# A change to a kernel

A Trainium2 kernel in raw Bass. Each change is traced through the code before it is run; then its result is given, and at the end why.

## The inputs

From the reference program:

~~~python
kernel_name = 'mk_gnn_preln_d4_gnn_r32_6ed1b3'
~~~

The reference program's inputs, by name, type and shape:

~~~text
x: float32 [3125, 128]
src: int32 [50000]
dst: int32 [50000]
edge_attr_128: float32 [50000, 128]
edge_attr_16: float32 [50000, 16]
edge_attr_4: float32 [50000, 4]
L0_gnn_W: float32 [4, 128, 32]
L0_gnn_att_src: float32 [4, 32]
L0_gnn_att_dst: float32 [4, 32]
L0_gnn_bias: float32 [4, 32]
L0_gnn_gamma: float32 [128]
L0_gnn_beta: float32 [128]
L1_gnn_We: float32 [128, 128]
L1_gnn_be: float32 [128]
L1_gnn_W1: float32 [256, 128]
L1_gnn_b1: float32 [128]
L1_gnn_W2: float32 [128, 128]
L1_gnn_b2: float32 [128]
L2_gnn_t_emb: float32 [512]
L2_gnn_c1_w1: float32 [260, 128]
L2_gnn_c1_b1: float32 [128]
L2_gnn_c1_g: float32 [128]
L2_gnn_c1_bt: float32 [128]
L2_gnn_c1_w2: float32 [128, 128]
L2_gnn_c1_b2: float32 [128]
L2_gnn_c2_w1: float32 [260, 128]
L2_gnn_c2_b1: float32 [128]
L2_gnn_c2_g: float32 [128]
L2_gnn_c2_bt: float32 [128]
L2_gnn_c2_w2: float32 [128, 128]
L2_gnn_c2_b2: float32 [128]
L2_gnn_tm_w: float32 [512, 128]
L2_gnn_tm_b: float32 [128]
L2_gnn_n1_g: float32 [128]
L2_gnn_n1_b: float32 [128]
L2_gnn_n2_g: float32 [128]
L2_gnn_n2_b: float32 [128]
L2_gnn_qw: float32 [128, 128]
L2_gnn_qb: float32 [128]
L2_gnn_kw: float32 [128, 128]
L2_gnn_kb: float32 [128]
L2_gnn_vw: float32 [128, 128]
L2_gnn_vb: float32 [128]
L2_gnn_ew: float32 [4, 8]
L2_gnn_eb: float32 [8]
L2_gnn_ow: float32 [128, 128]
L2_gnn_ob: float32 [128]
L2_gnn_an_g: float32 [128]
L2_gnn_an_b: float32 [128]
L3_gnn_W: float32 [128, 128]
L3_gnn_edge_w: float32 [16, 128]
L3_gnn_b: float32 [128]
~~~

## The kernel

This version passes the check below. Parts that the changes do not touch are left out, as marked.

~~~python
import concourse.bass as bass
from concourse import mybir
from contextlib import ExitStack
F32 = mybir.dt.float32
I32 = mybir.dt.int32
U8 = mybir.dt.uint8
ALU = mybir.AluOpType
ACT = mybir.ActivationFunctionType
AX = mybir.AxisListType
N = 3125
E = 50000
D = 128
P = 128
BN = 32
NBUK = -(-N // BN)
TILES = -(-N // P)
NP = TILES * P
NB = NP // BN
EP = 125
# ... lines 20 to 26 stand in the diff
MGROUPS = NB // GB
MSLOTS = NB * CAPS
MW = MG * P
OVER = MSLOTS * P
SLOTS_MIN = (E - CAP + NBUK * (P - 1)) // P
TRIPS = -(-SLOTS_MIN // (RING * GS))
GROUPS = TRIPS * RING
SLOTS = GROUPS * GS
REC = 152
META = 24
TR = 96
CH = 400
NCH = NP // CH
BF16 = mybir.dt.bfloat16
BIG = 1.0e30
EPS = 1e-5
class Chain:
    def __init__(self, eng, sem, base=0):
        self.eng, self.sem, self.base, self.k = eng, sem, base, 0
    def __call__(self, ins):
        self.k += 1
        ins.then_inc(self.sem, 1)
        self.eng.wait_ge(self.sem, self.base + self.k)
class Build:
    def __init__(self, nc, ctx):
        self.nc, self.ctx, self.n = nc, ctx, 0
    def name(self, s):
        self.n += 1
        return f"{s}_{self.n}"
    def sb(self, s, shape, dt=F32, ctx=None):
        return (ctx or self.ctx).enter_context(self.nc.sbuf_tensor(self.name(s), shape, dt))
    def ps(self, s, shape, ctx, dt=F32):
        return ctx.enter_context(self.nc.psum_tensor(self.name(s), shape, dt))
    def sem(self, s):
        self.sems.append(self.nc.alloc_semaphore(self.name(s)))
        return self.sems[-1]
    def dram(self, s, shape, dt=F32):
        return self.nc.dram_tensor(self.name(s), shape, dt, kind="Internal").ap()
def phase(f):
    def run(nc, B, *args, **kw):
        B.sems = []
        f(nc, B, *args, **kw)
        nc.clear_and_free_semaphores(B.sems)
# ... lines 70 to 86 left out
def span(n, size):
    return slice(n * size, (n + 1) * size) if isinstance(n, int) else bass.ds(n * size, size)
def at(start, size):
    return slice(start, start + size) if isinstance(start, int) else bass.ds(start, size)
# ... lines 91 to 98 left out
def constants(nc, B, A, K):
# ... lines 100 to 114 left out
    K.spread = {4: B.sb("spread4", [TR, P], BF16), 8: B.sb("spread8", [TR, 2 * P], BF16)}
# ... lines 116 to 132 left out
    with ExitStack() as ph:
        att = B.sb("att", [P, 2, D], ctx=ph)
        prod = B.sb("prod", [P, 2, D], ctx=ph)
# ... lines 136 to 209 left out
        def _(ve):
# ... lines 211 to 229 left out
            for heads, t in ((4, sp4), (8, sp8)):
                link(nc.vector.tensor_copy(K.spread[heads][:, :], t[:, :, :].rearrange("p h n -> p (h n)")))
            ve.wait_ge(s_w, loads[0])
            w0 = K.w0[:, 0:D]
            for j in range(2):
                link(nc.vector.tensor_tensor(prod[:, j, :], w0, att[:, j, :], ALU.mult))
                link(nc.vector.tensor_reduce(K.w0[:, D + 4 * j:D + 4 * j + 4],
                                             prod[:, j, :].rearrange("p (h f) -> p h f", h=4),
                                             AX.X, ALU.add))
            for t, rows in [(K.ca[0], D), (K.ca[1], D), (K.cb[0], D), (K.cb[1], D),
                            (K.cs[0], TR), (K.cs[1], TR)]:
                t3 = t[:, :].rearrange("p (g k) -> p g k", g=8)
                link(nc.vector.tensor_reduce(gm[0:rows, 0, :], t3, AX.X, ALU.add))
                link(nc.vector.tensor_scalar(gm[0:rows, 1, :], gm[0:rows, 0, :], 1.0 / 16, None, ALU.mult))
                link(nc.vector.tensor_tensor(t3, t3, bc(gm[0:rows, 1, :].unsqueeze(2), [rows, 8, 16]),
# ... lines 245 to 259 left out
def rank_edges(nc, B, A, K):
# ... lines 261 to 270 left out
    with ExitStack() as ph:
# ... lines 272 to 310 left out
        def _(po):
# ... lines 312 to 316 left out
            po.sem_inc(s_add, 1)
# ... lines 318 to 323 left out
        def _(ve):
# ... lines 325 to 333 left out
            nc.vector.tensor_reduce(cnt[:, :], mask[:, :, :], AX.X, ALU.add).then_inc(s_cnt, 1)
# ... lines 335 to 346 left out
            for k in range(4):
                link(nc.vector.tensor_scalar(cmp[:, :], ends[:, :], K.slotid[:, k:k + 1], None, ALU.is_le))
                link(nc.vector.tensor_reduce(sb_f[:, k:k + 1], cmp[:, :], AX.X, ALU.add))
# ... lines 350 to 391 left out
def scatter_records(nc, B, A, K):
    W = 8
# ... lines 394 to 399 left out
    with ExitStack() as ph:
# ... lines 401 to 407 left out
        attr = A["edge_attr_128"].rearrange("(p j) d -> p j d", p=EP)
        @block.sync
        def _(sp):
# ... lines 411 to 413 left out
            with sp.Fori(0, STEPS // 2) as i:
                for g in range(2):
                    sp.wait_ge(s_free, i * 2 + g + 1)
                    sp.dma_start(stage[:, g, :, 0:D], attr[:, bass.ds(i * (2 * W) + g * W, W), :]).then_inc(s_attr[g], 16)
        @block.gpsimd
        def _(po):
            with po.Fori(0, STEPS // 2) as i:
                for g in range(2):
                    po.wait_ge(s_attr[g], i * 16 + 16)
                    po.wait_ge(s_stage, i * 2 + g + 1)
                    po.sem_inc(s_go, 1)
# ... lines 425 to 438 left out
        def _(ve):
# ... lines 440 to 446 left out
            ve.sem_inc(s_free, 2)
            with ve.Fori(0, STEPS // 2) as i:
                for g in range(2):
                    ve.wait_ge(s_done[g], i * (16 * W) + 16 * W)
                    ve.sem_inc(s_free, 1)
@phase
def make_operands(nc, B, A, K, reg):
    G, ng = reg.slots, reg.groups
# ... lines 455 to 460 left out
    with ExitStack() as ph:
# ... lines 462 to 497 left out
        def _(ac):
            with guard(ac):
                ac.sem_inc(s_row, 1)
# ... lines 501 to 511 left out
        def _(ve):
            with guard(ve):
                nc.vector.memset(T[:, :, :], 0.0).then_inc(s_z, 1)
                ve.wait_ge(s_z, 1)
                ve.sem_inc(s_free, 2)
                ve.sem_inc(s_t, 1)
                with ve.Fori(0, ng // 2) as i:
                    for g in range(2):
# ... lines 520 to 534 left out
                        ve.sem_inc(s_free, 1)
@phase
def load_x(nc, B, A, K):
    s_in, s_z, s_tr, s_cp = B.sem("x_loaded"), B.sem("x_padded"), B.sem("x_transposed"), B.sem("x_copied")
    with ExitStack() as ph:
        xn = B.sb("xn", [P, TILES, D], F32, ph)
        ps = [B.ps("ps", [P, P], ph) for _ in range(2)]
# ... lines 542 to 556 left out
        def _(ve):
            nc.vector.memset(xn[:, full, :], 0.0).then_inc(s_z, 1)
            for t in range(TILES):
                ve.wait_ge(s_tr, t + 1)
                nc.vector.tensor_copy(K.X[:, t * P:(t + 1) * P], ps[t % 2][:, :]).then_inc(s_cp, 1)
@phase
def norm_nodes(nc, B, A, K):
    s_tr, s_xc, s_v, s_sd = B.sem("x_transposed"), B.sem("x_copied"), B.sem("stat_chain"), B.sem("deviations")
    s_sq, s_h, s_hb, s_hc = B.sem("roots"), B.sem("normed"), B.sem("h_transposed"), B.sem("h_copied")
    with ExitStack() as ph:
# ... lines 567 to 575 left out
        def _(pe):
            for t in range(TILES):
                if t >= 2:
                    pe.wait_ge(s_xc, t - 1)
                nc.tensor.transpose(psx[t % 2][:, :], K.X[:, t * P:(t + 1) * P], K.ident[:, :]).then_inc(s_tr, 1)
# ... lines 581 to 611 left out
def project_nodes(nc, B, K, pairs, width, table, row=None, scale=1.0):
# ... lines 613 to 615 left out
        ps = [B.ps("ps", [P, 512], ph) for _ in range(2)]
# ... lines 617 to 648 left out
def feature_product(nc, B, K, pairs, consume, steps, act=None):
    s_mm, s_v = B.sem("chunk_product"), B.sem("chunk_chain")
    with ExitStack() as ph:
        ps = [B.ps("ps", [P, 512], ph) for _ in range(2)]
# ... lines 653 to 670 left out
def group_norm(nc, B, K, X, gamma, beta, func, Y):
    s_mm, s_c, s_sq = B.sem("group_mean"), B.sem("centred"), B.sem("squared")
    s_var, s_rt, s_v, s_n, s_y = B.sem("group_var"), B.sem("root"), B.sem("norm_chain"), B.sem("normed"), B.sem("written")
    with ExitStack() as ph:
        sq = B.sb("sq", [P, 2, CH], F32, ph)
        rs = B.sb("rs", [P, 2, CH], F32, ph)
        ps = [B.ps("ps", [P, 512], ph) for _ in range(2)]
# ... lines 678 to 680 left out
        def _(pe):
            for c in range(NCH):
# ... lines 683 to 685 left out
                nc.tensor.matmul(ps[c % 2][:, 0:CH], K.gmean[:, :], X[:, sl], start=True, stop=True).then_inc(s_mm, 1)
# ... lines 687 to 689 left out
        def _(ac):
            for c in range(NCH):
                sl = slice(c * CH, (c + 1) * CH)
                ac.wait_ge(s_c, c + 1)
                nc.scalar.activation(sq[:, c % 2, :], X[:, sl], ACT.Square).then_inc(s_sq, 1)
                ac.wait_ge(s_v, 3 * c + 1)
                nc.scalar.activation(rs[:, c % 2, :], rs[:, c % 2, :], ACT.Sqrt).then_inc(s_rt, 1)
            for c in range(NCH):
                sl = slice(c * CH, (c + 1) * CH)
                ac.wait_ge(s_v, 3 * c + 3)
                nc.scalar.activation(Y[:, sl], X[:, sl], func, bias=beta[:, :], scale=gamma[:, :]).then_inc(s_y, 1)
        @block.vector
        def _(ve):
            link = Chain(ve, s_v)
            for c in range(NCH):
                sl = slice(c * CH, (c + 1) * CH)
                ve.wait_ge(s_mm, c + 1)
                nc.vector.tensor_tensor(X[:, sl], X[:, sl], ps[c % 2][:, 0:CH], ALU.subtract).then_inc(s_c, 1)
# ... lines 708 to 711 left out
                link(nc.vector.tensor_tensor(X[:, sl], X[:, sl], rs[:, c % 2, :], ALU.mult))
# ... lines 713 to 747 left out
def overflow_pass(nc, B, K, kind, gather=None, gw=0, linear=None, lw=0, store=None, tab=None, tw=0, ts=0,
              static=None, gcol=None, btcol=None, MX=None, heads=0, LG=None):
    uses_T = kind not in ("sum", "attr")
    is_max = kind in ("gatmax", "logits")
    NS = 2 if kind in ("gat", "attr", "attn") else 1
    HG = heads // 4 if heads else 0
    W = gw or lw
# ... lines 755 to 763 left out
    with ExitStack() as ph:
        rows = B.sb("rows", [P, RING, GS, W], F32, ph)
        idx = B.sb("idx", [P, RING, GS], I32, ph) if gw else None
        T = B.sb("T", [TR, RING, GS * P], F32, ph) if uses_T else None
        lg = B.sb("lg", [P, RING, GS, 8], F32, ph) if kind == "attn" else None
# ... lines 769 to 774 left out
        mx = B.sb("mx", [P, 2, GS], F32, ph)
        pe1 = B.ps("expanded", [P, GS, D], ph)
        pl = B.ps("edge_logits", [P, GS, 8], ph)
        pt = B.ps("logits_T", [heads, GS * P], ph) if is_max else None
        wT = B.sb("wT", [heads, GS * P], F32, ph) if is_max else None
        s_tt, s_tc = B.sem("logits_transposed"), B.sem("logits_copied")
        pm = [B.ps("spread", [P, GS, P], ph) for _ in range(2)] if is_max else None
        psum = B.ps("sums", [P, GS, 2, BN], ph)
        block = ph.enter_context(nc.Block())
        hv = {"gat": (4, 32), "attn": (8, 16)}.get(kind)
        @block.sync
        def _(sp):
            with overflowed(sp, K):
                with sp.Fori(0, TRIPS) as i:
                    for g in range(RING):
# ... lines 790 to 793 left out
                        else:
                            sp.dma_start(rows[:, g, :, :], linear[:, bass.ds(n * GS, GS), 0:W]).then_inc(s_rows[g], 16)
                        if kind == "attn":
# ... lines 797 to 799 left out
        if gw:
            @block.gpsimd
            def _(po):
                with overflowed(po, K):
                    with po.Fori(0, TRIPS) as i:
                        for g in range(RING):
                            po.wait_ge(s_idx[g], i * 16 + 16)
                            po.sem_inc(s_go, 1)
                            for k in range(GS):
                                nc.gpsimd.indirect_dma_start(
                                    out=rows[:, g, k, :], out_offset=None, in_=gather,
                                    in_offset=bass.IndirectOffsetOnAxis(ap=idx[:, g, k:k + 1], axis=0)).then_inc(s_rows[g], 16)
        @block.tensor
        def _(pe):
            with overflowed(pe, K):
                with pe.Fori(0, TRIPS) as i:
                    for g in range(RING):
# ... lines 817 to 821 left out
                        if kind in ("gat", "attn", "conv", "logits"):
                            wd = tw
                            for k in range(GS):
                                v = bucket(k)
                                o = pe1[:, k, 0:wd] if wd == D else pl[:, k, 0:wd]
                                mm = nc.tensor.matmul(o, T[0:BN, g, k * P:(k + 1) * P], tab[0:BN, bass.ds(v * ts, wd)],
                                                      start=True, stop=kind != "conv", skip_group_check=True)
                                if kind == "conv":
                                    mm = nc.tensor.matmul(o, T[:, g, k * P:(k + 1) * P], static[:, :], start=False,
                                                          stop=True, skip_group_check=True)
                                if kind == "logits":
# ... lines 833 to 835 left out
                        if kind == "prod":
# ... lines 837 to 840 left out
                        if is_max:
                            if kind == "gatmax":
# ... lines 843 to 846 left out
                            for k in range(GS):
                                a = rows[:, g, k, D:D + 4] if kind == "gatmax" else w[:, k, :]
                                mm = nc.tensor.transpose(pt[:, k * P:(k + 1) * P], a, K.ident[:, :])
                            mm.then_inc(s_tt, 1)
                            pe.wait_ge(s_tc, n + 1)
                            for hg in range(HG):
                                nc.tensor.matmul(pm[hg][:, :, :].rearrange("p k e -> p (k e)"),
                                                 K.neg[:, :, :].rearrange("p h n -> p (h n)"), T[:, g, :],
                                                 start=True, stop=False)
                                mm = nc.tensor.matmul(pm[hg][:, :, :].rearrange("p k e -> p (k e)"),
                                                      K.hs32[0:heads, hg, :], wT[:, :], start=False, stop=True)
                            mm.then_inc(s_sum, 1)
                        else:
                            if kind in ("sum", "attr"):
                                pe.wait_ge(s_rows[g], i * row_incs + row_incs)
                            pe.wait_ge(s_val, n + 1)
                            for k in range(GS):
                                src = rows[:, g, k, 0:D] if kind in ("sum", "attr") else m[:, k, :]
                                mm = nc.tensor.matmul(psum[:, k, 0, :], src, oh[:, k, :], start=True, stop=True,
                                                      skip_group_check=True)
                                if NS == 2:
                                    second = K.ones[:, :] if kind == "attr" else w[:, k, 0:hv[0]]
# ... lines 869 to 872 left out
        def _(ac):
            with overflowed(ac, K):
                with ac.Fori(0, TRIPS) as i:
                    for g in range(RING):
                        n = i * RING + g
                        if store is not None:
                            ac.wait_ge(s_rows[g], i * row_incs + row_incs)
                            s0, s1, dram = store
                            ac.dma_start(dram[:, bass.ds(n * GS, GS), :], rows[:, g, :, s0:s1]).then_inc(s_kept[g], 16)
                        if kind in ("gat", "attn"):
                            ac.wait_ge(s_lk, n + 1)
                            nc.scalar.activation(w[:, :, 0:hv[0]], z[:, :, 0:hv[0]], ACT.Exp).then_inc(s_act, 1)
                        if kind == "conv":
# ... lines 886 to 889 left out
                        if is_max:
                            ac.wait_ge(s_tt, n + 1)
                            nc.scalar.copy(wT[:, :], pt[:, :]).then_inc(s_tc, 1)
                        if kind == "logits":
                            ac.wait_ge(s_val, n + 1)
                            ac.dma_start(LG[:, bass.ds(n * GS, GS), :], w[:, :, :]).then_inc(s_lg[g], 16)
        per = {"gatmax": 5, "gat": 7, "sum": 4, "attr": 4, "conv": 19, "logits": 7, "attn": 4, "prod": 4}[kind]
        @block.vector
        def _(ve):
            with overflowed(ve, K):
                nc.vector.memset(psum[:, :, :, :], 0.0).then_inc(s_z, 1)
                ve.wait_ge(s_z, 1)
                ve.sem_inc(s_free, RING)
                with ve.Fori(0, TRIPS) as i:
                    link = Chain(ve, s_v, i * (per * RING))
                    for g in range(RING):
# ... lines 906 to 908 left out
                        if not is_max:
# ... lines 910 to 912 left out
                            if kind in ("sum", "attr"):
                                o.then_inc(s_val, 1)
                        if kind in ("gat", "attn", "conv", "prod", "logits"):
                            ve.wait_ge(s_exp, n + 1)
                        if kind not in ("sum", "attr", "gatmax"):
                            ve.wait_ge(s_rows[g], i * row_incs + row_incs)
                        r = rows[:, g, :, 0:D]
                        if kind == "gat":
                            link(nc.vector.tensor_tensor(w[:, :, 4:8], rows[:, g, :, D:D + 4], pl[:, :, 0:4], ALU.add))
# ... lines 922 to 924 left out
                            ve.sem_inc(s_lk, 1)
                        if kind == "attn":
# ... lines 927 to 929 left out
                        if kind in ("gat", "attn"):
                            ve.wait_ge(s_act, n + 1)
                            h, f = hv
                            for k in range(GS):
                                mm = nc.vector.tensor_tensor(m[:, k, :].rearrange("p (h f) -> p h f", h=h),
                                                             rows[:, g, k, 0:D].rearrange("p (h f) -> p h f", h=h),
                                                             bc(w[:, k, 0:h].unsqueeze(2), [P, h, f]), ALU.mult)
                            mm.then_inc(s_val, 1)
                        if kind == "prod":
                            nc.vector.tensor_tensor(m[:, :, :], r, pe1[:, :, :], ALU.mult).then_inc(s_val, 1)
                        if kind == "logits":
                            link(nc.vector.tensor_tensor(m[:, :, :], r, pe1[:, :, :], ALU.mult))
                            link(nc.vector.tensor_reduce(z[:, :, :].rearrange("p k h -> p (k h)"),
                                                         m[:, :, :].rearrange("p k (h f) -> p (k h) f", h=8), AX.X, ALU.add))
                            nc.vector.tensor_tensor(w[:, :, :], z[:, :, :], pl[:, :, :], ALU.add).then_inc(s_val, 1)
                        if kind == "conv":
                            nc.vector.tensor_tensor(m[:, :, :], r, pe1[:, :, :], ALU.add).then_inc(s_lk, 1)
                            ve.wait_ge(s_act, 2 * n + 1)
                            link(nc.vector.tensor_reduce(y[:, 0, :], sq[:, :, :].rearrange("p k (h f) -> p (k h) f", h=8),
                                                         AX.X, ALU.add))
# ... lines 950 to 952 left out
                            for _ in range(3):
                                link(nc.vector.scalar_tensor_tensor(out=y[:, 2, :], in0=y[:, 1, :], scalar=-0.5,
                                                                    in1=y[:, 0, :], op0=ALU.mult, op1=ALU.mult))
                                link(nc.vector.tensor_tensor(y[:, 2, :], y[:, 2, :], y[:, 1, :], ALU.mult))
                                link(nc.vector.scalar_tensor_tensor(out=y[:, 1, :], in0=y[:, 2, :], scalar=1.5,
                                                                    in1=y[:, 1, :], op0=ALU.add, op1=ALU.mult))
                            link(nc.vector.tensor_tensor(m[:, :, :].rearrange("p k (h f) -> p (k h) f", h=8),
                                                         m[:, :, :].rearrange("p k (h f) -> p (k h) f", h=8),
                                                         bc(y[:, 1, :].unsqueeze(2), [P, GS * 8, 16]), ALU.mult))
                            link(nc.vector.tensor_tensor(m[:, :, :], m[:, :, :], bc(gcol.unsqueeze(1), [P, GS, D]), ALU.mult))
                            link(nc.vector.tensor_tensor(sq[:, :, :], m[:, :, :], bc(btcol.unsqueeze(1), [P, GS, D]), ALU.add))
                            ve.sem_inc(s_lk, 1)
                            ve.wait_ge(s_act, 2 * n + 2)
                            ve.sem_inc(s_val, 1)
                        ve.wait_ge(s_sum, n + 1)
                        if is_max:
                            for hg in range(HG):
                                mm = nc.vector.tensor_reduce(mx[:, hg, :], pm[hg][:, :, :], AX.X, ALU.max)
                            link(mm)
                            for k in range(GS):
                                v = bucket(k)
                                dst = MX[:, :, bass.ds(v, 1)].rearrange("p g a -> p (g a)")
                                link(nc.vector.tensor_tensor(dst, dst, mx[:, 0:HG, k], ALU.max))
                        else:
                            for k in range(GS):
                                v = bucket(k)
                                dst = K.acc[:, 0:NS, bass.ds(v * BN, BN)]
                                link(nc.vector.tensor_tensor(dst, dst, psum[:, k, 0:NS, :], ALU.add))
                        if kind == "logits":
                            ve.wait_ge(s_lg[g], i * 16 + 16)
                        if store is not None:
                            ve.wait_ge(s_kept[g], i * 16 + 16)
                        ve.sem_inc(s_free, 1)
                    assert link.k == per * RING, (kind, link.k)
@phase
def bucket_pass(nc, B, K, kind, gather=None, gw=0, linear=None, lw=0, store=None, tab=None, tw=0, ts=0,
                static=None, gcol=None, btcol=None, MX=None, heads=0, LG=None):
    uses_T = kind not in ("sum", "attr")
    is_max = kind in ("gatmax", "logits")
    soft = kind in ("gat", "attn")
    wide = kind in ("conv", "prod", "logits")
    NS = 2 if kind in ("gat", "attr", "attn") else 1
# ... lines 995 to 1000 stand in the diff
    s_rows = [B.sem("rows_arrived") for _ in range(2)]
    s_kept = [B.sem("rows_kept") for _ in range(2)]
    s_rfree, s_tfree, s_go = B.sem("rows_free"), B.sem("operand_free"), B.sem("pool_go")
    s_exp, s_efree = B.sem("expanded"), B.sem("expanded_free")
    s_va = B.sem("vector_chain")
    s_sq, s_pre, s_val = B.sem("squared"), B.sem("before_activation"), B.sem("values_ready")
    s_w, s_oh, s_sum, s_done = B.sem("weights_made"), B.sem("onehot_made"), B.sem("summed"), B.sem("sums_kept")
    s_tt, s_tc, s_nt = B.sem("logits_transposed"), B.sem("logits_copied"), B.sem("complement_copied")
    s_spl = B.sem("logits_split")
    s_pm, s_mr, s_lk = B.sem("logits_spread"), B.sem("maxima_taken"), B.sem("logits_kept")
    with ExitStack() as ph:
        rows = B.sb("rows", [P, 2, MG, W], F32, ph)
        idx = B.sb("idx", [P, 2, MG], I32, ph) if gw else None
        T = B.sb("T", [TR, 2, MW], F32, ph) if uses_T else None
        oh = B.sb("oh", [P, 2, MG, BN], F32, ph) if not is_max else None
        nm = 1 if kind == "logits" else 2
        m = B.sb("m", [P, nm, MG, D], F32, ph) if kind in ("gat", "attn", "conv", "prod", "logits") else None
        sq = B.sb("sq", [P, 2, MG, D], F32, ph) if kind == "conv" else None
        y = B.sb("y", [P, 3, MG * 8], F32, ph) if kind == "conv" else None
        w = B.sb("w", [P, 2, MG, 8], F32, ph) if soft or is_max else None
        z = B.sb("z", [P, 2, MG, 8], F32, ph) if soft or kind == "logits" else None
        u = B.sb("u", [P, 2, MG, 4], F32, ph) if kind == "gat" else None
        w3 = B.sb("logit_parts", [P, 2, MG, 3 * heads], BF16, ph) if is_max else None
        rest = B.sb("rest", [P, MG, heads], F32, ph) if is_max else None
        LT = B.sb("logits_and_complement", [TR, 2, MW], BF16, ph) if is_max else None
        mx = B.sb("slot_maxima", [P, 2, HG, MG], F32, ph) if is_max else None
        oh5 = B.sb("bucket_counts", [P, 2, GB, BN], F32, ph) if kind == "attr" else None
        big = [B.ps("expanded", [P, 12, D], ph) for _ in range(2)] if kind in ("conv", "prod") else None
# ... lines 1029 to 1040 stand in the diff
        def _(sp):
            def load(n, g, r):
                sp.wait_ge(s_rfree, n + 1)
                if gw:
                    sp.dma_start(idx[:, g, :], K.reg_m.src[:, span(n, MG)]).then_inc(s_idx[g], 16)
                else:
                    sp.dma_start(rows[:, g, :, :], linear[:, span(n, MG), 0:W]).then_inc(s_rows[g], 16)
                if uses_T:
                    sp.wait_ge(s_tfree, n + 1)
                    sp.dma_start(T[:, g, :], K.reg_m.t[span(n, 1), :, :].rearrange("a r c -> (a r) c")).then_inc(s_t[g], 16)
            pipelined(sp, load, nothing)
        if gw:
            @block.gpsimd
            def _(po):
                def fetch(n, g, r):
                    po.wait_ge(s_idx[g], r * 16 + 16)
                    po.sem_inc(s_go, 1)
                    for k in range(MG):
                        nc.gpsimd.indirect_dma_start(
                            out=rows[:, g, k, :], out_offset=None, in_=gather,
                            in_offset=bass.IndirectOffsetOnAxis(ap=idx[:, g, k:k + 1], axis=0)).then_inc(s_rows[g], 16)
                pipelined(po, fetch, nothing)
        @block.tensor
        def _(pe):
            def expand(n, g, r):
                pe.wait_ge(s_t[g], r * 16 + 16)
                pe.wait_ge(s_efree, n + 1)
                if kind == "conv":
                    pe.wait_ge(s_rows[g], r * rowinc + rowinc)
                    for c in range(0, MG, 4):
                        c1 = min(MG, c + 4)
                        nc.tensor.matmul(big[g][:, c:c1, :].rearrange("p k d -> p (k d)"), K.ident[:, :],
                                         rows[:, g, c:c1, :].rearrange("p k d -> p (k d)"), start=True, stop=True,
                                         skip_group_check=True)
                for k in range(MG):
                    t = T[:, g, k * P:(k + 1) * P]
                    b = n * GB + k // CAPS
                    if kind == "prod":
                        o, a = big[g][:, k, :], static[:, :]
                    elif kind == "conv":
                        o, a = big[g][:, k, :], tab[:, at(b * ts, D)]
                    elif kind == "logits":
                        o, a = qe[:, k // 3, (k % 3) * ts:(k % 3) * ts + ts], tab[:, at(b * ts, ts)]
                    else:
                        o, a, t = pl[g][:, k, :], tab[:, span(b, tw)], t[0:BN, :]
                    mm = nc.tensor.matmul(o, t, a, start=kind != "conv", stop=True, skip_group_check=True)
                mm.then_inc(s_exp, 1)
            def sums(n, g, r):
                if kind in ("sum", "attr"):
                    pe.wait_ge(s_rows[g], r * rowinc + rowinc)
                    pe.wait_ge(s_oh, n + 1)
                else:
                    pe.wait_ge(s_val, n + 1)
                for b in range(GB):
                    for s in range(NS):
                        for j in range(CAPS):
                            k = b * CAPS + j
                            if kind == "attr" and s == 1:
                                if j == 0:
                                    mm = nc.tensor.matmul(psum[g][:, s, b, :], K.ones[:, :], oh5[:, g, b, :],
                                                          start=True, stop=True)
                                continue
                            if s == 0:
                                a = rows[:, g, k, 0:D] if kind in ("sum", "attr") else m[:, g, k, :]
                            else:
                                a = w[:, g, k, 0:h]
                            mm = nc.tensor.matmul(psum[g][0:a.shape[1], s, b, :], a, oh[:, g, k, :],
                                                  start=j == 0, stop=j == CAPS - 1)
                mm.then_inc(s_sum, 1)
            def spread(n, g, r):
# ... lines 1111 to 1118 stand in the diff
                                                  K.identb[:, :], start=True, stop=True, skip_group_check=True)
                        mm.then_inc(s_tt, 1)
                    if u == 0:
# ... lines 1122 to 1132 stand in the diff
                pipelined(pe, sums_free(pe, sums, s_done), nothing)
            elif kind == "gatmax":
                pipelined(pe, nothing, spread)
            elif kind == "logits":
                pipelined(pe, expand, spread)
            else:
                pipelined(pe, expand, sums_free(pe, sums, s_done))
        @block.scalar
        def _(ac):
            def keep_rows(n, g, r):
                ac.wait_ge(s_rows[g], r * rowinc + rowinc)
                c0, c1, dram = store
                ac.dma_start(dram[:, span(n, MG), :], rows[:, g, :, c0:c1]).then_inc(s_kept[g], 16)
            def complement(n, g, r):
                ac.wait_ge(s_t[g], r * 16 + 16)
                nc.scalar.copy(LT[0:64, g, :], T[0:64, g, :]).then_inc(s_nt, 1)
            def copy_T(n, g, r):
                for u, (k0, k1) in enumerate(units):
                    ac.wait_ge(s_tt, n * NU + u + 1)
                    nc.scalar.copy(LT[64:64 + 3 * heads, g, k0 * P:k1 * P],
                                   pt[64:64 + 3 * heads, 0:(k1 - k0) * P]).then_inc(s_tc, 1)
            def keep_sums(n, g, r):
                ac.wait_ge(s_sum, n + 1)
                if kind in ("gat", "attn"):
                    nc.scalar.copy(K.acc[0:h, 1, span(n, GB * BN)], psum[g][0:h, 1, :, :].rearrange("p b n -> p (b n)"))
                    o = nc.scalar.copy(K.acc[:, 0, span(n, GB * BN)], psum[g][:, 0, :, :].rearrange("p b n -> p (b n)"))
                else:
                    o = nc.scalar.copy(K.acc[:, 0:NS, span(n, GB * BN)],
                                       psum[g][:, :, :, :].rearrange("p s b n -> p s (b n)"))
                o.then_inc(s_done, 1)
            def first(n, g, r):
                if store is not None:
                    keep_rows(n, g, r)
                if kind in ("sum", "attr"):
                    keep_sums(n, g, r)
                if kind == "conv":
                    ac.wait_ge(s_exp, n + 1)
                    nc.scalar.activation(sq[:, g, :, :], big[g][:, 0:MG, :], ACT.Square).then_inc(s_sq, 1)
                if soft:
                    ac.wait_ge(s_pre, n + 1)
                    nc.scalar.activation(w[:, g, :, 0:h], z[:, g, :, 0:h], ACT.Exp).then_inc(s_w, 1)
            def second(n, g, r):
                if kind == "conv":
                    ac.wait_ge(s_pre, n + 1)
                    nc.scalar.activation(m[:, g, :, :], m[:, g, :, :], ACT.Silu).then_inc(s_val, 1)
                if kind == "logits":
                    complement(n, g, r)
                    ac.wait_ge(s_val, n + 1)
                    nc.scalar.copy(LG[:, span(n, MG * 8)], w[:, g, :, :].rearrange("p k h -> p (k h)"))
                    copy_T(n, g, r)
                elif kind == "gatmax":
                    complement(n, g, r)
# ... lines 1185 to 1199 stand in the diff
                                               bc(K.reg_m.dls[:, span(n, MG)].unsqueeze(2), [P, MG, BN]), ALU.is_equal)
            def maxima(n, g):
                for u, (k0, k1) in enumerate(units):
# ... lines 1203 to 1210 stand in the diff
                part = lambda j: w3[:, g, :, j * heads:(j + 1) * heads]
                link(nc.vector.tensor_copy(part(0), a))
                link(nc.vector.tensor_tensor(rest[:, :, :], a, part(0), ALU.subtract))
                link(nc.vector.tensor_copy(part(1), rest[:, :, :]))
                link(nc.vector.tensor_tensor(part(2), rest[:, :, :], part(1), ALU.subtract))
                ve.sem_inc(s_spl, 1)
            def first(n, g, r):
                link = Chain(ve, s_va, n * per_a)
                groups = lambda t: t.rearrange("p k (h f) -> p (k h) f", h=8)
                if kind == "sum":
                    onehot(n, g).then_inc(s_oh, 1)
                if kind == "attr":
                    link(onehot(n, g))
                    nc.vector.tensor_reduce(oh5[:, g, :, :], oh[:, g, :, :].rearrange("p (b j) n -> p b n j", b=GB),
                                            AX.X, ALU.add).then_inc(s_oh, 1)
                if kind in ("sum", "attr"):
                    ve.wait_ge(s_sum, n + 1)
                    ve.sem_inc(s_rfree, 1)
                if kind == "gatmax":
                    ve.wait_ge(s_rows[g], r * rowinc + rowinc)
                    split(link, rows[:, g, :, D:D + 4], g)
                    ve.wait_ge(s_kept[g], r * 16 + 16)
                    ve.sem_inc(s_rfree, 1)
                if soft:
                    onehot(n, g)
                    ve.wait_ge(s_exp, n + 1)
                    ve.wait_ge(s_rows[g], r * rowinc + rowinc)
                    if kind == "gat":
                        link(nc.vector.tensor_tensor(u[:, g, :, :], rows[:, g, :, D:D + 4], pl[g][:, :, 0:4], ALU.add))
                        link(nc.vector.scalar_tensor_tensor(out=u[:, g, :, :], in0=u[:, g, :, :], scalar=0.2,
                                                            in1=u[:, g, :, :], op0=ALU.mult, op1=ALU.max))
                        link(nc.vector.tensor_tensor(z[:, g, :, 0:4], u[:, g, :, :], pl[g][:, :, 4:8], ALU.subtract))
                    else:
                        link(nc.vector.tensor_tensor(z[:, g, :, :],
                                                     LG[:, span(n, MG * 8)].rearrange("p (k h) -> p k h", h=8),
                                                     pl[g][:, :, :], ALU.subtract))
                    ve.sem_inc(s_pre, 1)
                    ve.sem_inc(s_efree, 1)
                    ve.sem_inc(s_tfree, 1)
                    ve.wait_ge(s_w, n + 1)
                    link(nc.vector.tensor_tensor(m[:, g, :, :].rearrange("p k (h f) -> p k h f", h=h),
                                                 rows[:, g, :, 0:D].rearrange("p k (h f) -> p k h f", h=h),
                                                 bc(w[:, g, :, 0:h].unsqueeze(3), [P, MG, h, D // h]), ALU.mult))
                    ve.sem_inc(s_val, 1)
                    ve.sem_inc(s_rfree, 1)
                if kind == "prod":
                    onehot(n, g)
                    ve.wait_ge(s_exp, n + 1)
                    ve.wait_ge(s_rows[g], r * rowinc + rowinc)
                    link(nc.vector.tensor_tensor(m[:, g, :, :], rows[:, g, :, :], big[g][:, 0:MG, :], ALU.mult))
                    for s in (s_val, s_efree, s_tfree, s_rfree):
                        ve.sem_inc(s, 1)
# ... lines 1263 to 1278 stand in the diff
                    ve.wait_ge(s_kept[g], r * 16 + 16)
                    ve.sem_inc(s_rfree, 1)
                if kind == "conv":
                    onehot(n, g)
                    ve.wait_ge(s_sq, n + 1)
                    ve.sem_inc(s_rfree, 1)
                    ve.sem_inc(s_tfree, 1)
                    link(nc.vector.tensor_reduce(y[:, 0, :], groups(sq[:, g, :, :]), AX.X, ALU.add))
                    link(nc.vector.tensor_scalar(y[:, 0, :], y[:, 0, :], 1.0 / 16, EPS, ALU.mult, ALU.add))
                    link(nc.vector.tensor_scalar(y[:, 1, :].bitcast(I32), y[:, 0, :].bitcast(I32), -0.5,
                                                 float(0x5f3759df), ALU.mult, ALU.add))
                    for _ in range(3):
                        link(nc.vector.scalar_tensor_tensor(out=y[:, 2, :], in0=y[:, 1, :], scalar=-0.5,
                                                            in1=y[:, 0, :], op0=ALU.mult, op1=ALU.mult))
                        link(nc.vector.tensor_tensor(y[:, 2, :], y[:, 2, :], y[:, 1, :], ALU.mult))
                        link(nc.vector.scalar_tensor_tensor(out=y[:, 1, :], in0=y[:, 2, :], scalar=1.5,
                                                            in1=y[:, 1, :], op0=ALU.add, op1=ALU.mult))
                    link(nc.vector.tensor_tensor(groups(m[:, g, :, :]), groups(big[g][:, 0:MG, :]),
                                                 bc(y[:, 1, :].unsqueeze(2), [P, MG * 8, 16]), ALU.mult))
                    ve.sem_inc(s_efree, 1)
                    link(nc.vector.tensor_tensor(m[:, g, :, :], m[:, g, :, :], bc(gcol.unsqueeze(1), [P, MG, D]), ALU.mult))
                    link(nc.vector.tensor_tensor(m[:, g, :, :], m[:, g, :, :], bc(btcol.unsqueeze(1), [P, MG, D]), ALU.add))
                    ve.sem_inc(s_pre, 1)
                assert link.k == per_a, (kind, link.k)
            def second(n, g, r):
                if is_max:
                    maxima(n, g)
                    ve.sem_inc(s_tfree, 1)
            pipelined(ve, first, second)
def sums_free(eng, sums, s_done):
    def step(n, g, r):
        eng.wait_ge(s_done, n + 1)
        sums(n, g, r)
    return step
def bucket_maxima(nc, B, K, MX, groups, ps, pe):
    for hg in range(groups):
        for h in range(4):
            m = nc.tensor.matmul(ps[hg][:, h * NB:(h + 1) * NB], K.ident[:, 32 * h:32 * h + 32], MX[:, hg, :],
                                 start=True, stop=True, skip_group_check=True)
    return m
@phase
def gat_tables(nc, B, K, T0, MX, tab8, u4):
# ... lines 1321 to 1323 left out
    banks = -(-NB // per)
    with ExitStack() as ph:
# ... lines 1326 to 1328 left out
        ps = [B.ps("ps", [BN, 512], ph)]
# ... lines 1330 to 1336 left out
        def _(pe):
            bucket_maxima(nc, B, K, MX, 1, ps, pe).then_inc(s_mm, 1)
            pe.wait_ge(s_e, 1)
            for c in range(banks):
# ... lines 1341 to 1352 left out
        def _(ve):
# ... lines 1354 to 1366 left out
            for c in range(banks):
# ... lines 1368 to 1371 left out
def attn_table(nc, B, K, MX, tab8):
    s_mm, s_v = B.sem("maxima_spread"), B.sem("table_chain")
    with ExitStack() as ph:
        ps = [B.ps("ps", [BN, 512], ph) for _ in range(2)]
# ... lines 1376 to 1380 left out
        def _(ve):
            ve.wait_ge(s_mm, 1)
            tab = tab8[:, :].rearrange("p (b c) -> p b c", c=8)
            for hg in range(2):
                nc.vector.tensor_copy(tab[:, :, 4 * hg:4 * hg + 4],
                                      ps[hg][:, 0:4 * NB].rearrange("p (h b) -> p b h", h=4)).then_inc(s_v, 1)
            ve.wait_ge(s_v, 2)
@phase
def batch_norm(nc, B, K):
    s_v, s_r = B.sem("stat_chain"), B.sem("root")
    O = K.acc[:, 0, 0:N]
    with ExitStack() as ph:
# ... lines 1393 to 1399 left out
        def _(ve):
            link = Chain(ve, s_v)
            link(nc.vector.tensor_reduce(st[:, 0:1], O, AX.X, ALU.add))
# ... lines 1403 to 1405 left out
            link(nc.vector.tensor_reduce(st[:, 1:2], K.acc[:, 1, 0:N], AX.X, ALU.add))
# ... lines 1407 to 1411 left out
            link(nc.vector.tensor_tensor(K.X[:, 0:N], K.X[:, 0:N], O, ALU.add))
@phase
def store_x(nc, B, K, out):
    s_tr, s_cp, s_st = B.sem("transposed"), B.sem("copied"), B.sem("result_stored")
    with ExitStack() as ph:
        xn = B.sb("xn", [P, TILES, D], F32, ph)
        ps = [B.ps("ps", [P, P], ph) for _ in range(2)]
# ... lines 1419 to 1421 left out
        def _(pe):
            for t in range(TILES):
                if t >= 2:
                    pe.wait_ge(s_cp, t - 1)
                nc.tensor.transpose(ps[t % 2][:, :], K.X[:, t * P:(t + 1) * P], K.ident[:, :]).then_inc(s_tr, 1)
# ... lines 1427 to 1437 left out
def program(nc, A, out, upto=99):
    with ExitStack() as ctx:
        B = Build(nc, ctx)
# ... lines 1441 to 1444 left out
        K.X = B.sb("X", [P, NP])
# ... lines 1446 to 1451 left out
        class Region:
            def __init__(self, over, slots, groups, rec):
                self.over, self.slots, self.groups = over, slots, groups
                self.rec = rec.rearrange("(s p) w -> p s w", p=P)
                self.src = B.dram("sources", [P, slots * groups], I32)
                self.t = B.dram("operands", [groups, TR, slots * P])
                self.dls = B.sb("dst_local", [P, slots * groups])
            def rows(self, width):
                return B.dram("slot_rows", [P, self.slots * self.groups, width])
        K.reg_m = Region(False, MG, MGROUPS, K.rec[0:OVER, :])
# ... lines 1462 to 1465 left out
        def edge_pass(kind, kept=None, LG=None, **kw):
# ... lines 1467 to 1476 left out
        gs = [r.rows(132) for r in (K.reg_m, K.reg_o)]
        project_nodes(nc, B, K, [(K.H, [K.w0[:, :]])], 136, T0)
        with ExitStack() as l0:
# ... lines 1480 to 1484 left out
            edge_pass("gatmax", gather=T0, gw=136, kept=("store", 0, 132, gs), MX=MX, heads=4)
            gat_tables(nc, B, K, T0, MX, tab8, u4)
            edge_pass("gat", kept=("linear", 0, 132, gs), lw=132, tab=tab8, tw=8, ts=8, heads=4)
# ... lines 1488 to 1491 left out
            def spread(sl, ps, link):
# ... lines 1493 to 1500 left out
            feature_product(nc, B, K, [(K.hs32[0:4, 0, :], u4)], spread, 1)
# ... lines 1502 to 1507 left out
        edge_pass("attr", kept=("linear", 0, D, (K.reg_m.rec, K.reg_o.rec)), lw=D)
        with ExitStack() as l1:
# ... lines 1510 to 1523 left out
            def add_out(sl, ps, link):
                link(V.scalar_tensor_tensor(out=K.X[:, sl], in0=ps, scalar=K.c["L1_gnn_b2"][:, :], in1=K.X[:, sl],
# ... lines 1526 to 1534 left out
        for i, c in enumerate(("c1", "c2")):
# ... lines 1536 to 1539 left out
            edge_pass("conv", gather=rows_b, gw=D, tab=flat, tw=D, ts=TW, static=K.cs[i],
# ... lines 1541 to 1556 left out
        vs = [r.rows(D) for r in (K.reg_m, K.reg_o)]
# ... lines 1558 to 1561 left out
        LG = (B.sb("logits", [P, MSLOTS * 8]), K.reg_o.rows(8))
        load_table(nc, B, Q, tab, K.ew, False)
        edge_pass("logits", gather=KV, gw=2 * D, kept=("store", D, 2 * D, vs), MX=MX, heads=8, LG=LG,
                  tab=flat, tw=D, ts=TW, static=K.ew)
        tab8 = B.sb("tab8", [BN, NB * 8])
        attn_table(nc, B, K, MX, tab8)
        edge_pass("attn", kept=("linear", 0, D, vs), lw=D, tab=tab8, tw=8, ts=8, heads=8, LG=LG)
# ... lines 1569 to 1579 left out
        def add_layer(link):
            link(V.tensor_tensor(K.X[:, :], K.X[:, :], K.H[:, :], ALU.add))
            link(V.tensor_tensor(K.X[:, :], K.X[:, :], acc1, ALU.add))
# ... lines 1583 to 1587 left out
        edge_pass("prod", gather=rows_a, gw=D, static=K.w3)
        vector_phase(nc, B, lambda link: link(V.scalar_tensor_tensor(
            out=K.X[:, :], in0=acc0, scalar=K.c["L3_gnn_b"][:, :], in1=K.X[:, :], op0=ALU.add, op1=ALU.add)))
# ... lines 1591 to 1606 left out
~~~

## The check

Each version is built for the chip and then run in the instruction-level simulator with its race detector on. The run must end, and the outputs must be finite and agree with the reference within bounds. A version can fail by a data race, a semaphore race, a deadlock, NaN or inf, wrong values, a read of memory that it has not written, or a refusal by the build. The simulator fills memory that was never written with NaN and refuses most reads of bytes that still belong to an earlier tile. The race detector takes semaphore waits and drains, with what follows from them, as order. Queue order serves between TensorE's matmuls and transposes, except in the row-tile case below; on another engine it does not order a compute instruction's write after an earlier compute instruction's read, whatever the distance. It also counts as data races, when nothing orders them, two engines on one PSUM bank and 32-partition quadrant, reads included; two matmuls from different row tiles of one tiling mode into one bank and quadrant; and two Pool instructions in which different Q7 cores both read or both write the same 16 partitions, the cores being counted from each operand's start partition. A wait on an engine's compute instruction covers its earlier compute instructions. Most reads of SBUF or PSUM bytes last written under another tensor's name are refused, padding included.

## Change 1, to the kernel above

~~~diff
--- before.py
+++ after.py
@@ -20,7 +20,7 @@
 EC = E // EP
 RING = 4
 GS = 4
-CAPS = 5
+CAPS = 3
 CAP = CAPS * P
 GB = 2
 MG = GB * CAPS
@@ -995,6 +995,10 @@
     HG = heads // 4 if heads else 0
     W = gw or lw
     h = {"gat": 4, "attn": 8}.get(kind, 0)
+    units = [(k, min(k + 4, MG)) for k in range(0, MG, 4)]
+    NU = len(units)
+    NM = 2 if (NU * HG) % 3 else 3
+    k3 = MG // 3 * 3
     rowinc = 16 * MG if gw else 16
     s_idx = [B.sem("indices_read") for _ in range(2)]
     s_t = [B.sem("operand_read") for _ in range(2)]
@@ -1029,12 +1033,10 @@
         qe = B.ps("query_and_edge", [P, 4, 512], ph) if kind == "logits" else None
         pl = [B.ps("edge_logits", [P, MG, 8], ph) for _ in range(2)] if soft else None
         pt = B.ps("logits_T", [TR, 512], ph) if is_max else None
-        pm = [B.ps("spread", [P, 4, P], ph) for _ in range(3)] if is_max else None
+        pm = [B.ps("spread", [P, 4, P], ph) for _ in range(NM)] if is_max else None
         psum = [B.ps("sums", [P, NS, GB, BN], ph) for _ in range(2)] if not is_max else None
         block = ph.enter_context(nc.Block())
         ne = 1 if kind == "logits" else 2
-        units = [(k, min(k + 4, MG)) for k in range(0, MG, 4)]
-        NU = len(units)
         def nothing(n, g, r):
             pass
         @block.sync
@@ -1111,8 +1113,7 @@
                 pe.wait_ge(s_spl, n + 1)
                 for u in range(NU + 1):
                     if u < NU:
-                        if not (u == 0 and isinstance(n, int) and n == 0):
-                            pe.wait_ge(s_tc, n * NU + u)
+                        pe.wait_ge(s_tc, n * NU + u + 1)
                         for k in range(*units[u]):
                             j = k - units[u][0]
                             mm = nc.tensor.matmul(pt[64:64 + 3 * heads, j * P:(j + 1) * P], w3[:, g, k, :],
@@ -1122,11 +1123,11 @@
                         pe.wait_ge(s_nt, n + 1)
                         continue
                     k0, k1 = units[u - 1]
-                    pe.wait_ge(s_tc, n * NU + u)
+                    pe.wait_ge(s_tc, n * NU + u + 1)
                     for hg in range(HG):
                         q = (u - 1) * HG + hg
                         pe.wait_ge(s_mr, n * (NU * HG) + q + 1)
-                        nc.tensor.matmul(pm[q % 3][:, 0:k1 - k0, :].rearrange("p k e -> p (k e)"),
+                        nc.tensor.matmul(pm[q % NM][:, 0:k1 - k0, :].rearrange("p k e -> p (k e)"),
                                          K.spread[heads][0:64 + 3 * heads, hg * P:(hg + 1) * P],
                                          LT[0:64 + 3 * heads, g, k0 * P:k1 * P], start=True, stop=True).then_inc(s_pm, 1)
             if kind in ("sum", "attr"):
@@ -1185,15 +1186,16 @@
                     copy_T(n, g, r)
                 elif kind not in ("sum", "attr"):
                     keep_sums(n, g, r)
+            ac.sem_inc(s_tc, 1)
             pipelined(ac, first, second)
-        per_a = {"conv": 15, "gat": 4, "attn": 2, "prod": 1, "logits": 9, "gatmax": 4, "attr": 1}.get(kind, 0)
+        per_a = {"conv": 15, "gat": 4, "attn": 2, "prod": 1, "logits": 9 if MG % 3 else 7, "gatmax": 4, "attr": 1}.get(kind, 0)
         @block.vector
         def _(ve):
             ve.sem_inc(s_rfree, 2)
             ve.sem_inc(s_tfree, 2)
             ve.sem_inc(s_done, 2)
             ve.sem_inc(s_efree, ne)
-            ve.sem_inc(s_mr, 3)
+            ve.sem_inc(s_mr, NM)
             def onehot(n, g):
                 ve.wait_ge(s_done, n + 1)
                 return nc.vector.tensor_tensor(oh[:, g, :, :], bc(K.iota[:, 0:BN].unsqueeze(1), [P, MG, BN]),
@@ -1203,8 +1205,8 @@
                     for hg in range(HG):
                         q = u * HG + hg
                         ve.wait_ge(s_pm, n * (NU * HG) + q + 1)
-                        nc.vector.tensor_reduce(mx[:, g, hg, k0:k1], pm[q % 3][:, 0:k1 - k0, :], AX.X, ALU.max).then_inc(s_mr, 1)
-                ve.wait_ge(s_mr, n * (NU * HG) + NU * HG + 3)
+                        nc.vector.tensor_reduce(mx[:, g, hg, k0:k1], pm[q % NM][:, 0:k1 - k0, :], AX.X, ALU.max).then_inc(s_mr, 1)
+                ve.wait_ge(s_mr, n * (NU * HG) + NU * HG + NM)
                 nc.vector.tensor_reduce(MX[:, :, span(n, GB)], mx[:, g, :, :].rearrange("p a (b j) -> p a b j", b=GB),
                                         AX.X, ALU.max)
             def split(link, a, g):
@@ -1263,16 +1265,18 @@
                 if kind == "logits":
                     ve.wait_ge(s_exp, n + 1)
                     ve.wait_ge(s_rows[g], r * rowinc + rowinc)
-                    banks = qe[:, 0:3, 0:3 * ts].rearrange("p b (s c) -> p b s c", s=3)
-                    three = lambda t: t.rearrange("p (b s) c -> p b s c", s=3)
-                    link(nc.vector.tensor_tensor(three(m[:, 0, 0:9, :]), three(rows[:, g, 0:9, 0:D]),
-                                                 banks[:, :, :, 0:D], ALU.mult))
-                    link(nc.vector.tensor_tensor(m[:, 0, 9, :], rows[:, g, 9, 0:D], qe[:, 3, 0:D], ALU.mult))
+                    for k0, k1, c in [(0, k3, 3)] + ([(k3, MG, MG - k3)] if k3 < MG else []):
+                        banks = qe[:, k0 // 3:-(-k1 // 3), 0:c * ts].rearrange("p b (s c) -> p b s c", s=c)
+                        slots = lambda t: t.rearrange("p (b s) c -> p b s c", s=c)
+                        link(nc.vector.tensor_tensor(slots(m[:, 0, k0:k1, :]), slots(rows[:, g, k0:k1, 0:D]),
+                                                     banks[:, :, :, 0:D], ALU.mult))
                     link(nc.vector.tensor_reduce(z[:, g, :, :].rearrange("p k h -> p (k h)"), groups(m[:, 0, :, :]),
                                                  AX.X, ALU.add))
-                    link(nc.vector.tensor_tensor(three(w[:, g, 0:9, :]), three(z[:, g, 0:9, :]),
-                                                 banks[:, :, :, D:ts], ALU.add))
-                    link(nc.vector.tensor_tensor(w[:, g, 9, :], z[:, g, 9, :], qe[:, 3, D:ts], ALU.add))
+                    for k0, k1, c in [(0, k3, 3)] + ([(k3, MG, MG - k3)] if k3 < MG else []):
+                        banks = qe[:, k0 // 3:-(-k1 // 3), 0:c * ts].rearrange("p b (s c) -> p b s c", s=c)
+                        slots = lambda t: t.rearrange("p (b s) c -> p b s c", s=c)
+                        link(nc.vector.tensor_tensor(slots(w[:, g, k0:k1, :]), slots(z[:, g, k0:k1, :]),
+                                                     banks[:, :, :, D:ts], ALU.add))
                     ve.sem_inc(s_val, 1)
                     ve.sem_inc(s_efree, 1)
                     split(link, w[:, g, :, :], g)
~~~

### Trace

1. The hunks in order.
 - `CAPS` 5 → 3: changes `CAP`, `MG`, `MSLOTS`, `MW`, `OVER`, `SLOTS_MIN`, and every tile sized by `MG`.
 - `units`, `NU` move up; `NM` and `k3` are new.
 - `pm` gets `NM` PSUM tensors, not 3.
 - `spread`: waits on `s_tc` become `n * NU + u + 1`, with no exception for the first group; `pm[q % NM]`.
 - Scalar: `ac.sem_inc(s_tc, 1)` before its pipeline; `per_a["logits"]` is 9 or 7.
 - Vector: `ve.sem_inc(s_mr, NM)`, `maxima` with `q % NM` and the end wait `+ NM`.
 - The logits branch loops over ranges `(k0, k1, c)` of `qe`, `m`, `rows`, `z`, `w`.

2. Numbers. TILES = 25, NP = 3200, NB = 100, NBUK = 98. CAP = 384, MG = 6, MW = 768, MGROUPS = 50 as before, MSLOTS = 300, OVER = 38400. SLOTS_MIN = (50000 − 384 + 12446) // 128 = 484, so TRIPS = 31, GROUPS = 124, SLOTS = 496. With CAPS = 5 it was 482, again 31 trips and 496 slots. The `range(4)` slot ids cover 512, enough for 496.

3. Do the fixed slots still hold the edges? 50000 / 98 is about 510 edges per bucket, above 384. At most 98 × 384 = 37632 edges fit, so the overflow region must be used whatever the destinations are. SLOTS_MIN counts the worst rounding of the rest over 98 buckets, so 496 slots suffice. The consequence is that the body under `overflowed(...)` surely runs; that body is examined in steps 10 to 12.

4. Units: [(0,4), (4,6)], NU = 2. For gatmax HG = 1, NU·HG = 2, 2 % 3 ≠ 0, NM = 2. For logits HG = 2, NU·HG = 4, 4 % 3 = 1, NM = 2. For other kinds the value is unused. Does the `pm` rotation stay aligned over groups? It restarts at `q = 0` each group, so NU·HG must be a multiple of NM: 2 % 2 = 0 and 4 % 2 = 0. With three tensors it would have failed, since 4 % 3 = 1; the new NM closes that.

5. `s_mr` for logits. Seed 2. Group 0: q = 0 waits 1, q = 1 waits 2, q = 2 waits 3, which needs the reduce of q = 0, the last reader of `pm[0]`. Group 25, q = 0 waits 101 = 2 + 99, so reduce number 98 (counting from 0) is done, the previous user of `pm[0]`. The last group's end wait is 49·4 + 4 + 2 = 202 = 2 + 200. The count closes. Only TensorE writes `pm` and only the Vector engine reads it, each write after the reader's increment.

6. `s_tc`. Seed 1 from the Scalar queue. Group 0, u = 0: wait 1, met by the seed. u = 1: wait 2, met by the copy of unit 0; this guards both overwriting `pt` and reading `LT` of unit 0. u = 2: wait 3, the copy of unit 1. Group 1, u = 0: wait 3. Group 49, u = 2: wait 101 = 1 + 100. Could the seed race with a copy's increment? The seed is issued ahead of `pipelined`, and the first copy waits `s_tt`, whose transposes wait `s_tc >= 1`, hence the seed. It closes. Kinds without `spread` leave a seed that nobody waits for, cleared with the phase's semaphores.

7. Can `complement` overwrite `LT[0:64, g]` while TensorE reads it for group n − 2? The Scalar engine has by then waited for the last `s_tt` of group n − 1, whose transposes stand behind all spread matmuls of group n − 2; the Trainium skill's TensorE page says matmuls complete in program order. No hazard.

8. Logits ranges. k3 = 6, so the list is only (0, 6, 3). `banks` = `qe[:, 0:2, 0:408]` viewed as [P, 2, 3, 136]; slot 5 went to bank 1 at 272:408, below 512. `m[:, 0, 0:6, :]` and `rows[:, g, 0:6, 0:D]` split into 2 × 3, and so do `w` and `z`. The lambda reads the current `c`. One PSUM input per instruction. Links: 1 + 1 + 1 + 4 in `split` = 7, and MG % 3 = 0 selects 7, so the assertion holds. The `qe` reads end before `s_efree`, since each link waits.

9. Other users of MG. Conv identity matmuls cover 0:4 and 4:6 of `big`, banks 0 and 1, then each slot accumulates; 4·128 columns is one bank. Transposes of unit 1 fill `pt` columns 0:256, copied to `LT` 512:768, inside MW. `(b j)` with b = 2 gives j = 3 in `maxima` and `oh5`. `sums` starts at j = 0 and stops at j = 2. rowinc = 96 matches 6 gathers. PSUM for logits is 4 + 1 + 2 = 7 banks. SBUF only shrinks: `logits` falls to 300·8·4 = 9600 bytes.

10. Overflow body, ordering. Single `pe1` and `pl`: TensorE returns to expanding only after its sums of n, which waited `s_val` n + 1, raised after the Vector reads. `m`, `oh`, `w` are rewritten after `ve.wait_ge(s_sum, n + 1)`. `pt` is reused after `s_tc`. `wT` for n + 1 is written after `s_tt`, behind the matmuls that read it. `LG` and kept rows are waited for before `s_free`. For logits, `pm` is reused after `s_val` n + 1, raised behind the linked reduce. For gatmax the wait that protects `pm` would stand in the left-out lines 817 to 821 or 843 to 846; it cannot be settled here.

11. Overflow counts: gatmax 1 + 4 = 5; logits 2 + 1 + 4 = 7; sum and prod 4. Conv: 1, the left-out ones, 9 Newton steps, 3, and 4, giving 17 plus two left out, against 19. Consistent. PSUM is at most 1 + 1 + 1 + 2 + 1 = 6 banks.

12. What does the accumulate read? `dst = K.acc[:, 0:NS, ...]` with NS = 2 for "gat" takes all 128 partitions of plane 1, while `bucket_pass` for gat keeps only `K.acc[0:h, 1, ...]`, 4 partitions. The `psum` side is zeroed by the memset. Partitions 4 to 127 of plane 1 need an earlier write; gat is the first pass that keeps sums. Whether `K.acc` is cleared at setup would be in the left-out lines, so no fault is shown. For attn, the attr pass has already written plane 1 on all partitions. This is the riskiest access.

13. Does the overflow result join correctly? Sums are added to the kept ones; maxima use `ALU.max` into `MX` before the tables are built, and attn and gat subtract the same maximum in both regions, so the softmax stays consistent. Padding slots have empty one-hots and add nothing.

14. Weighing. The changed lines close: pm rotation, seeds, ranges and link counts all agree. What remains is that the overflow body now runs, with two points resting on left-out lines: plane 1 of `K.acc` in gat and the `pm` reuse in gatmax. Neither is shown wrong. Riskiest new access is the gat accumulate into `K.acc`, where the printed lines do not show who wrote partitions 4 to 127; for the changed buffers the closing line is `ve.sem_inc(s_mr, NM)`. The forecast is a pass, with an unwritten read as the main alternative.

Verdict before the run: it passes the check (chance of passing: 62 in 100).

### Result

The version passed the check.

## Why change 1 passed

A near version failed with a data race:

~~~text
PsumBankConflict: PSUM bank conflict (core 0): PE WRITE(spread_258) and the earlier DVE READ(spread_258) both use PSUM bank 1, partitions 0-31, and nothing orders them: the earlier instruction is DVE instruction #1441 and engine PE is only synchronized with DVE instructions through #1440.
Prior Instruction I-2358 : DVE TensorReduce wait:S[logits_spread_246]>=R[DVE_tmp_2355] out=[dt.float32@slot_maxima_256_set:[[12, 128], [1, 4]]] in=[dt.float32@spread_258_set:[[512, 128], [128, 4], [1, 128]]] op=AluOpType.max axis=AxisListType.X  update:S[maxima_taken_247]++1
[cut]
~~~

From that version to this one:

~~~diff
--- before.py
+++ after.py
@@ -996,4 +996,8 @@
     W = gw or lw
     h = {"gat": 4, "attn": 8}.get(kind, 0)
+    units = [(k, min(k + 4, MG)) for k in range(0, MG, 4)]
+    NU = len(units)
+    NM = 2 if (NU * HG) % 3 else 3
+    k3 = MG // 3 * 3
     rowinc = 16 * MG if gw else 16
     s_idx = [B.sem("indices_read") for _ in range(2)]
@@ -1030,11 +1034,8 @@
         pl = [B.ps("edge_logits", [P, MG, 8], ph) for _ in range(2)] if soft else None
         pt = B.ps("logits_T", [TR, 512], ph) if is_max else None
-        pm = [B.ps("spread", [P, 4, P], ph) for _ in range(3)] if is_max else None
+        pm = [B.ps("spread", [P, 4, P], ph) for _ in range(NM)] if is_max else None
         psum = [B.ps("sums", [P, NS, GB, BN], ph) for _ in range(2)] if not is_max else None
         block = ph.enter_context(nc.Block())
         ne = 1 if kind == "logits" else 2
-        units = [(k, min(k + 4, MG)) for k in range(0, MG, 4)]
-        NU = len(units)
-        k3 = MG // 3 * 3
         def nothing(n, g, r):
             pass
@@ -1127,5 +1128,5 @@
                         q = (u - 1) * HG + hg
                         pe.wait_ge(s_mr, n * (NU * HG) + q + 1)
-                        nc.tensor.matmul(pm[q % 3][:, 0:k1 - k0, :].rearrange("p k e -> p (k e)"),
+                        nc.tensor.matmul(pm[q % NM][:, 0:k1 - k0, :].rearrange("p k e -> p (k e)"),
                                          K.spread[heads][0:64 + 3 * heads, hg * P:(hg + 1) * P],
                                          LT[0:64 + 3 * heads, g, k0 * P:k1 * P], start=True, stop=True).then_inc(s_pm, 1)
@@ -1195,5 +1196,5 @@
             ve.sem_inc(s_done, 2)
             ve.sem_inc(s_efree, ne)
-            ve.sem_inc(s_mr, 3)
+            ve.sem_inc(s_mr, NM)
             def onehot(n, g):
                 ve.wait_ge(s_done, n + 1)
@@ -1205,6 +1206,6 @@
                         q = u * HG + hg
                         ve.wait_ge(s_pm, n * (NU * HG) + q + 1)
-                        nc.vector.tensor_reduce(mx[:, g, hg, k0:k1], pm[q % 3][:, 0:k1 - k0, :], AX.X, ALU.max).then_inc(s_mr, 1)
-                ve.wait_ge(s_mr, n * (NU * HG) + NU * HG + 3)
+                        nc.vector.tensor_reduce(mx[:, g, hg, k0:k1], pm[q % NM][:, 0:k1 - k0, :], AX.X, ALU.max).then_inc(s_mr, 1)
+                ve.wait_ge(s_mr, n * (NU * HG) + NU * HG + NM)
                 nc.vector.tensor_reduce(MX[:, :, span(n, GB)], mx[:, g, :, :].rearrange("p a (b j) -> p a b j", b=GB),
                                         AX.X, ALU.max)
~~~

The easiest place to break is the rotation of `pm` in `spread`. It restarts at `q = 0` in every group, while `s_mr` counts through all groups, so the waits match the buffers only when NU·HG is a multiple of the buffer count. With MG = 6, NU·HG is 2 for gatmax and 4 for logits. `NM = 2 if (NU * HG) % 3 else 3` gives 2 in both. The count before the change was MG = 10, NU = 3, products 3 and 6, which suited three buffers.

The near version kept three buffers and seed 3. In gatmax, group n at q = 0 waits for 2n + 1, which assures reduces 0 to 2n − 3. The previous reader of `pm[0]` is reduce 2n − 2, one short. The message shows that read not covered: PE is synchronized through DVE #1440, the read is #1441. Its `slot_maxima_256` row of 12 = 2·1·6 and its 4-slot output identify gatmax, unit 0. With NM = 2 the same wait assures reduces through 2n − 2.

Logits with three buffers would also fall short: 4n + 1 assures reduces through 4n − 3, while `pm[0]` was last read by 4n − 1 (not run). The deciding count comes from the code. The bank rule is in the message, and the Trainium skill's PSUM page gives such an overlap as a hardware error.

The trace in hindsight. The forecast was right. Steps 4 and 5 decided it: the multiple of NM, then the `s_mr` counts, which recount correctly (group 25 waits 101, reduce 98, end 202).

Step 4 is false in "For other kinds the value is unused". `ve.sem_inc(s_mr, NM)` runs for every kind; nobody waits on it there, so the conclusion stands.

Steps 10, 11 and 12 rested on left-out lines: step 10 for `pm` in gatmax, and also for its logits claim, since the `s_val` wait in the `is_max` branch is not printed; step 11 for two conv links; step 12 for the writer of `K.acc` plane 1. The pass settles these doubts for the simulator: the checker found no race there and refused no read.

To carry over. When a change alters how many units a group has, and a buffer index restarts each group while its semaphore keeps counting, check that units per group are a multiple of the buffer count, for each kind, and that the seed equals that count.
